# Reordering the value projections of the first two chunks around the start of the attention pass, with a new PSUM bank for one of them

A Trainium2 kernel in raw Bass, reviewed for correctness before it was run.

## The reference

~~~python
import numpy as np
import jax
import jax.numpy as jnp
def _softmax(x, axis=-1):
    return jax.nn.softmax(x, axis=axis)
def _gelu(x):
    return jax.nn.gelu(x, approximate=True)
def _silu(x):
    return jax.nn.silu(x)
def _sigmoid(x):
    return jax.nn.sigmoid(x)
def _layernorm(x, axis=-1, eps=1e-05):
    m = jnp.mean(x, axis=axis, keepdims=True)
    v = jnp.var(x, axis=axis, keepdims=True)
    return (x - m) / jnp.sqrt(v + eps)
def _scatter_add(tgt, idx, src, axis=0):
    return tgt.at[idx].add(src)
def _segment_sum(src, seg, n):
    return jax.ops.segment_sum(src, seg, n)
kernel_name = 'mk_seq_preln_d1_jaxref_r8_bb622b'
def setup_inputs(seed: int=0):
    np.random.seed(seed)
    _w = jnp.asarray
    def _L0_attn_setup():
        import jax, jax.numpy as jnp
        import numpy as np
        B, S, D, H = (4, 256, 128, 16)
        HD = D // H
        LN_EPS = 1e-05
        KERN_EPS = 1e-06
        def kernel_func(q, k):
            scores = jnp.einsum('bhqd,bhkd->bhqk', q, k) / jnp.sqrt(jnp.asarray(HD, q.dtype))
            w = jax.nn.relu(scores)
            return w / (jnp.sum(w, axis=-1, keepdims=True) + KERN_EPS)
        key = jax.random.key(seed)
        k1, k2, k3 = jax.random.split(key, 3)
        scale = 1.0 / np.sqrt(D)
        return {'x': jax.random.normal(k1, (B, S, D), dtype=jnp.float32), 'w_qkv': jax.random.normal(k2, (D, 3 * D), dtype=jnp.float32) * scale, 'w_out': jax.random.normal(k3, (D, D), dtype=jnp.float32) * scale, 'b_out': jnp.zeros((D,), dtype=jnp.float32), 'gamma': jnp.ones((D,), dtype=jnp.float32), 'beta': jnp.zeros((D,), dtype=jnp.float32)}
    _L0_attn_in = _L0_attn_setup()
    def _L0_ffn_setup():
        import jax, jax.numpy as jnp
        import numpy as np
        INPUT_SIZE = 128
        OUTPUT_SIZE = 128
        key = jax.random.key(seed)
        kx, kt, kp, ktn, kpn = jax.random.split(key, 5)
        x = jax.random.normal(kx, (8, 256, INPUT_SIZE), dtype=jnp.float32)
        theta = jax.random.normal(kt, (INPUT_SIZE, OUTPUT_SIZE), dtype=jnp.float32) * 0.02
        phi = jax.random.normal(kp, (INPUT_SIZE, OUTPUT_SIZE), dtype=jnp.float32) * 0.02
        theta_noise = jax.random.normal(ktn, (INPUT_SIZE, OUTPUT_SIZE), dtype=jnp.float32) * 0.01
        phi_noise = jax.random.normal(kpn, (INPUT_SIZE, OUTPUT_SIZE), dtype=jnp.float32) * 0.01
        return {'x': x, 'theta': theta, 'phi': phi, 'theta_noise': theta_noise, 'phi_noise': phi_noise}
    _L0_ffn_in = _L0_ffn_setup()
    _d = {'L0_attn_x': _L0_attn_in['x'], 'L0_attn_w_qkv': _L0_attn_in['w_qkv'], 'L0_attn_w_out': _L0_attn_in['w_out'], 'L0_attn_b_out': _L0_attn_in['b_out'], 'L0_attn_gamma': _L0_attn_in['gamma'], 'L0_attn_beta': _L0_attn_in['beta'], 'L0_ffn_theta': _L0_ffn_in['theta'], 'L0_ffn_phi': _L0_ffn_in['phi'], 'L0_ffn_theta_noise': _L0_ffn_in['theta_noise'], 'L0_ffn_phi_noise': _L0_ffn_in['phi_noise']}
    _x0 = _d['L0_attn_x']
    _d['L0_attn_x'] = jax.random.normal(jax.random.fold_in(jax.random.key(seed), 1), (1, 2048, 128), dtype=_x0.dtype)
    del _x0
    return _d
def reference(L0_attn_x, L0_attn_w_qkv, L0_attn_w_out, L0_attn_b_out, L0_attn_gamma, L0_attn_beta, L0_ffn_theta, L0_ffn_phi, L0_ffn_theta_noise, L0_ffn_phi_noise):
    def _L0_attn_ref(x, w_qkv, w_out, b_out, gamma, beta):
        import jax, jax.numpy as jnp
        import numpy as np
        B, S, D, H = (4, 256, 128, 16)
        HD = D // H
        LN_EPS = 1e-05
        KERN_EPS = 1e-06
        def kernel_func(q, k):
            scores = jnp.einsum('bhqd,bhkd->bhqk', q, k) / jnp.sqrt(jnp.asarray(HD, q.dtype))
            w = jax.nn.relu(scores)
            return w / (jnp.sum(w, axis=-1, keepdims=True) + KERN_EPS)
        Bx, Sx, _ = x.shape
        qkv = (x @ w_qkv).reshape(Bx, Sx, H, 3 * HD)
        q, k, v = jnp.split(qkv, 3, axis=-1)
        q = q.transpose(0, 2, 1, 3)
        k = k.transpose(0, 2, 1, 3)
        v = v.transpose(0, 2, 1, 3)
        attn = kernel_func(q, k)
        out = jnp.einsum('bhqk,bhkd->bhqd', attn, v)
        out = out.transpose(0, 2, 1, 3).reshape(Bx, Sx, D)
        out = out @ w_out + b_out
        y = x + out
        mu = jnp.mean(y, axis=-1, keepdims=True)
        var = jnp.var(y, axis=-1, keepdims=True)
        return (y - mu) * jax.lax.rsqrt(var + LN_EPS) * gamma + beta
    def _L0_ffn_ref(x, theta, phi, theta_noise, phi_noise):
        import jax, jax.numpy as jnp
        import numpy as np
        INPUT_SIZE = 128
        OUTPUT_SIZE = 128
        real = jnp.einsum('bti,io->bto', x, jnp.cos(theta + theta_noise))
        imag = jnp.einsum('bti,io->bto', x, jnp.sin(phi + phi_noise))
        return jnp.sqrt(real * real + imag * imag)
    x = L0_attn_x
    x = x + _L0_attn_ref(_layernorm(x, axis=-1), L0_attn_w_qkv, L0_attn_w_out, L0_attn_b_out, L0_attn_gamma, L0_attn_beta)
    x = x + _L0_ffn_ref(_layernorm(x, axis=-1), L0_ffn_theta, L0_ffn_phi, L0_ffn_theta_noise, L0_ffn_phi_noise)
    return x
_drawn_inputs = setup_inputs
def setup_inputs(seed=0):
    import zlib
    import numpy as np
    out = dict(_drawn_inputs(seed))
    spreads = {'L0_attn_b_out': (0.0, 0.1), 'L0_attn_gamma': (1.0, 0.2), 'L0_attn_beta': (0.0, 0.1)}
    factors = {'L0_ffn_theta': 8.0, 'L0_ffn_theta_noise': 8.0}
    for name, (base, spread) in spreads.items():
        noise = np.random.default_rng([zlib.crc32(name.encode()), seed]).standard_normal(out[name].shape)
        drawn = base * np.exp(spread * noise) if base else spread * noise
        out[name] = jnp.asarray(drawn.astype(out[name].dtype))
    for name, factor in factors.items():
        out[name] = (out[name] * factor).astype(out[name].dtype)
    return out
~~~

## The kernel before

This version passed the check below.

~~~python
import math
from contextlib import ExitStack
import concourse.bass as bass
from concourse import mybir
F32 = mybir.dt.float32
F32R = mybir.dt.float32r
ALU = mybir.AluOpType
ACT = mybir.ActivationFunctionType
P = 128
S, D, H = 2048, 128, 16
HD = D // H
NT = S // P
TPC = 4
NC = NT // TPC
CW = TPC * P
G = 4
HPG = H // G
VW = 32
STEPS = G * NT
W_STEPS = 4
WARM_UP = 12
PSUM_PAIRS = 3
LN_EPS = 1e-5
DEN_EPS = 1e-6 * math.sqrt(HD)
TWO_PI = 2 * math.pi
ROUND = 1.5 * 2.0**23
TWO_PI_PARTS = (6.28125, 0.0019340515136718750, TWO_PI - 6.28125 - 0.0019340515136718750)
PI_BELOW = 3.1415925
NORM_SEQ = 2
POST_SEQ = 6
class Own:
    def __init__(self, engine, sem, base=0):
        self.engine, self.sem, self.base, self.n = engine, sem, base, 0
    def __call__(self, instruction):
        self.n += 1
        instruction.then_inc(self.sem, 1)
        self.engine.wait_ge(self.sem, self.base + self.n)
def block_kernel(nc, x, w_qkv, w_out, b_out, gamma, beta, theta, phi, theta_noise, phi_noise, out):
    x_v = x.rearrange("o (p t) d -> p (o t) d", p=P)
    out_v = out.rearrange("o (p t) d -> p (o t) d", p=P)
    ctx = ExitStack()
    with ctx:
        def sb(name, shape, dt=F32):
            return ctx.enter_context(nc.sbuf_tensor(name, shape, dt))
        def sem(name):
            return ctx.enter_context(nc.semaphore(name))
        ident = sb("ident", [P, P])
        x_sb = sb("x_sb", [P, NT, D])
        xn = sb("xn", [P, NT, D])
        x_beta = sb("x_beta", [P, NT, D])
        xT = sb("xT", [P, NT * P])
        wqkv_sb = sb("wqkv_sb", [P, 3 * D])
        w3 = sb("w3", [P, 3, D])
        wout_sb = sb("wout_sb", [P, D])
        bout_b = sb("bout_b", [P, D])
        gamma_b = sb("gamma_b", [P, D])
        beta_b = sb("beta_b", [P, D])
        k_hi = sb("k_hi", [P, S], F32R)
        k_lo = sb("k_lo", [P, S], F32R)
        q_hi = sb("q_hi", [P, S], F32R)
        q_lo = sb("q_lo", [P, S], F32R)
        k_rep = sb("k_rep", [P, G, S], F32R)
        q_rep = sb("q_rep", [P, G, CW], F32R)
        v_sb = sb("v_sb", [P, NT, H, VW])
        w_buf = sb("w_buf", [P, W_STEPS, HPG, CW])
        pv_sb = sb("pv_sb", [P, CW])
        den = sb("den", [P, TPC, HPG])
        o_sb = sb("o_sb", [P, TPC, D])
        oT = sb("oT", [P, CW])
        y = sb("y", [P, TPC, D])
        z = sb("z", [P, TPC, D])
        x1 = sb("x1", [P, TPC, D])
        x1n = sb("x1n", [P, TPC, D])
        x1T = sb("x1T", [P, CW])
        sq = sb("sq", [P, 2, CW])
        x2 = sb("x2", [P, TPC, D])
        angles = sb("angles", [P, 4, D])
        turns = sb("turns", [P, 2, D])
        ffn_w = sb("ffn_w", [P, 2, D])
        stats = sb("stats", [P, NT, 6])
        mv = sb("mv", [P, NT, 2])
        inv_var = sb("inv_var", [P, NT])
        rstd = sb("rstd", [P, NT])
        stats_p = sb("stats_p", [P, TPC, 6])
        mv_p = sb("mv_p", [P, TPC, 2])
        iv_p = sb("iv_p", [P, TPC])
        spare = sb("spare", [P, 1])
        spare_act = sb("spare_act", [P, 1])
        rs_p = sb("rs_p", [P, TPC])
        sc = [ctx.enter_context(nc.psum_tensor(f"sc{i}", [P, 2, CW], F32)) for i in range(PSUM_PAIRS)]
        pv = [ctx.enter_context(nc.psum_tensor(f"pv{i}", [P, CW], F32)) for i in range(2)]
        xT_bank = [sc[0][:, 0, :], sc[0][:, 1, :], pv[1][:, :], pv[1][:, :]]
        k_bank = [sc[1][:, 0, :], sc[1][:, 1, :], pv[1][:, :], pv[1][:, :]]
        v_bank = [sc[2][:, 0, :], sc[2][:, 1, :], pv[1][:, :], pv[1][:, :]]
        q_bank = [pv[0][:, :], pv[0][:, :], pv[1][:, :], pv[0][:, :]]
        x_loaded = [sem(f"x_loaded{c}") for c in range(NC)]
        wqkv_loaded = sem("wqkv_loaded")
        consts_loaded = sem("consts_loaded")
        angles_loaded = sem("angles_loaded")
        ident_zero = sem("ident_zero")
        ident_ready = sem("ident_ready")
        w3_ready = sem("w3_ready")
        v_pad = sem("v_pad")
        ln_own = sem("ln_own")
        var_ready = sem("var_ready")
        rstd_ready = sem("rstd_ready")
        xn_ready = sem("xn_ready")
        xT_done = sem("xT_done")
        xT_ready = sem("xT_ready")
        k_done = sem("k_done")
        q_done = sem("q_done")
        v_done = sem("v_done")
        k_hi_ready = sem("k_hi_ready")
        k_lo_ready = sem("k_lo_ready")
        q_hi_ready = sem("q_hi_ready")
        q_lo_ready = sem("q_lo_ready")
        v_ready = sem("v_ready")
        k0_loaded = [sem(f"k0_loaded{c}") for c in range(NC)]
        k_loaded = [None] + [sem(f"k_loaded{g}") for g in range(1, G)]
        q_first = sem("q_first")
        q_loaded = [sem(f"q_loaded{g}") for g in range(G)]
        xb_ready = sem("xb_ready")
        trig_own = sem("trig_own")
        angles_ready = sem("angles_ready")
        ffn_w_ready = sem("ffn_w_ready")
        scores = [sem("scores_act"), sem("scores_dve")]
        relu = [sem("relu_act"), sem("relu_dve")]
        pv_done = sem("pv_done")
        pv_out = sem("pv_out")
        pvT_done = sem("pvT_done")
        norm_own = sem("norm_own")
        normed = sem("normed")
        oT_done = sem("oT_done")
        oT_ready = sem("oT_ready")
        proj_done = sem("proj_done")
        post_own = sem("post_own")
        y_ready = sem("y_ready")
        iv_ready = sem("iv_ready")
        rs_ready = sem("rs_ready")
        z_ready = sem("z_ready")
        z_own = sem("z_own")
        x1_ready = sem("x1_ready")
        x1n_ready = sem("x1n_ready")
        x1T_done = sem("x1T_done")
        x1T_ready = sem("x1T_ready")
        real_done = sem("real_done")
        imag_done = sem("imag_done")
        sq_ready = sem("sq_ready")
        sum_ready = sem("sum_ready")
        abs_ready = sem("abs_ready")
        x2_ready = sem("x2_ready")
        stored = sem("stored")
        def chunk(c):
            return bass.ds(c * TPC, TPC)
        def row(v, d):
            return v[:, :].unsqueeze(1).to_broadcast([P, d, D])
        with nc.Block() as block:
            @block.sync
            def _(sp):
                def replicate_q(c, g):
                    for j in range(4):
                        src = q_lo if j % 2 else q_hi
                        sp.dma_start(
                            q_rep[j:P:4, g, :].bitcast(F32),
                            src[32 * g:32 * g + 32, bass.ds(c * CW, CW)].bitcast(F32),
                        ).then_inc(q_loaded[g], 16)
                def replicate_k(g, lo, n, done, parts=range(4)):
                    for j in parts:
                        src = k_lo if j // 2 else k_hi
                        sp.dma_start(
                            k_rep[j:P:4, g, lo:lo + n].bitcast(F32),
                            src[32 * g:32 * g + 32, lo:lo + n].bitcast(F32),
                        ).then_inc(done, 16)
                def store(c):
                    sp.wait_ge(x2_ready, c + 1)
                    sp.dma_start(out_v[:, chunk(c), :], x2[:, :, :]).then_inc(stored, 16)
                def next_queries(c, g):
                    if isinstance(c, int):
                        sp.wait_ge(q_lo_ready, c + 2)
                    for s in scores:
                        sp.wait_ge(s, STEPS * c + NT * (g + 1))
                    replicate_q(c + 1, g)
                sp.dma_start(x_sb[:, 0:TPC, :], x_v[:, 0:TPC, :]).then_inc(x_loaded[0], 16)
                sp.dma_start(wqkv_sb[:, :], w_qkv).then_inc(wqkv_loaded, 16)
                for c in range(1, NC):
                    sp.dma_start(x_sb[:, chunk(c), :], x_v[:, chunk(c), :]).then_inc(x_loaded[c], 16)
                for dst, src in ((bout_b, b_out), (gamma_b, gamma), (beta_b, beta)):
                    sp.dma_start(dst[:, :], src.partition_broadcast(P)).then_inc(consts_loaded, 16)
                sp.dma_start(wout_sb[:, :], w_out).then_inc(consts_loaded, 16)
                for n, src in enumerate((theta, phi, theta_noise, phi_noise)):
                    sp.dma_start(angles[:, n, :], src).then_inc(angles_loaded, 16)
                for c in range(NC):
                    sp.wait_ge(k_hi_ready, c + 1)
                    replicate_k(0, c * CW, CW, k0_loaded[c], (0, 1))
                    sp.wait_ge(k_lo_ready, c + 1)
                    replicate_k(0, c * CW, CW, k0_loaded[c], (2, 3))
                    if c == 0:
                        sp.wait_ge(q_lo_ready, 1)
                        for j in (1, 3):
                            sp.dma_start(q_rep[j:P:4, 0, :].bitcast(F32),
                                         q_lo[0:32, 0:CW].bitcast(F32)).then_inc(q_loaded[0], 16)
                for g in range(1, G):
                    replicate_q(0, g)
                    replicate_k(g, 0, S, k_loaded[g])
                for g in range(G):
                    next_queries(0, g)
                with sp.Fori(1, NC - 1) as c:
                    next_queries(c, 0)
                    next_queries(c, 1)
                    store(c - 1)
                    next_queries(c, 2)
                    next_queries(c, 3)
                store(NC - 2)
                store(NC - 1)
                sp.wait_ge(stored, 16 * NC)
            @block.gpsimd
            def _(pool):
                nc.gpsimd.memset(ident[:, :], 0.0).then_inc(ident_zero, 1)
                pool.wait_ge(ident_zero, 1)
                nc.gpsimd.affine_select(out=ident[:, :], in_=ident[:, :], compare_op=ALU.not_equal, fill=1.0,
                                        base=0, pattern=[[-1, P]], channel_multiplier=1).then_inc(ident_ready, 1)
                pool.wait_ge(wqkv_loaded, 16)
                for n in range(3):
                    src = wqkv_sb[:, :].rearrange("p (h c d) -> p c h d", h=H, c=3)[:, n]
                    nc.gpsimd.tensor_copy(w3[:, n, :].rearrange("p (h d) -> p h d", h=H), src).then_inc(w3_ready, 1)
                for g in range(G):
                    heads = slice(HPG * g, HPG * (g + 1))
                    nc.gpsimd.memset(v_sb[:, :, heads, HD + 1:VW], 0.0).then_inc(v_pad, 1)
                    nc.gpsimd.memset(v_sb[:, :, heads, HD:HD + 1], 1.0).then_inc(v_pad, 1)
                    if g == 0:
                        pool.wait_ge(q_hi_ready, 1)
                        for j in (0, 2):
                            pool.dma_start(q_rep[j:P:4, 0, :].bitcast(F32),
                                           q_hi[0:32, 0:CW].bitcast(F32)).then_inc(q_first, 16)
                pool.wait_ge(consts_loaded, 64)
                pool.wait_ge(xn_ready, NC)
                pool.wait_ge(xT_done, NC)
                for c in range(NC):
                    nc.gpsimd.tensor_tensor(xn[:, chunk(c), :], xn[:, chunk(c), :], row(bout_b, TPC),
                                            ALU.add).then_inc(xb_ready, 1)
                    nc.gpsimd.tensor_tensor(x_beta[:, chunk(c), :], x_sb[:, chunk(c), :], row(beta_b, TPC),
                                            ALU.add).then_inc(xb_ready, 1)
                def post(c):
                    pool.wait_ge(z_ready, c + 1)
                    if not isinstance(c, int) or c > 0:
                        pool.wait_ge(x2_ready, c)
                    nc.gpsimd.tensor_tensor(y[:, :, :], z[:, :, :], row(gamma_b, TPC), ALU.mult).then_inc(z_own, 1)
                    pool.wait_ge(z_own, c + 1)
                    nc.gpsimd.tensor_tensor(x1[:, :, :], y[:, :, :], x_beta[:, chunk(c), :],
                                            ALU.add).then_inc(x1_ready, 1)
                    pool.wait_ge(sq_ready, 2 * c + 2)
                    nc.gpsimd.tensor_tensor(sq[:, 0, :], sq[:, 0, :], sq[:, 1, :], ALU.add).then_inc(sum_ready, 1)
                    pool.wait_ge(abs_ready, c + 1)
                    if not isinstance(c, int) or c > 0:
                        pool.wait_ge(stored, 16 * c)
                    nc.gpsimd.tensor_tensor(x2[:, :, :].rearrange("p t d -> p (t d)"), sq[:, 1, :],
                                            x1[:, :, :].rearrange("p t d -> p (t d)"),
                                            ALU.add).then_inc(x2_ready, 1)
                pool.wait_ge(xb_ready, 2 * NC)
                post(0)
                with pool.Fori(1, NC) as c:
                    post(c)
            @block.scalar
            def _(act):
                def root(c):
                    act.wait_ge(var_ready, c + 1)
                    nc.scalar.activation(rstd[:, chunk(c)], inv_var[:, chunk(c)], ACT.Sqrt).then_inc(rstd_ready, 1)
                def take_xT(c):
                    act.wait_ge(xT_done, c + 1)
                    nc.scalar.copy(xT[:, c * CW:(c + 1) * CW], xT_bank[c]).then_inc(xT_ready, 1)
                def take_k(c):
                    act.wait_ge(k_done, c + 1)
                    nc.scalar.copy(k_hi[:, c * CW:(c + 1) * CW], k_bank[c]).then_inc(k_hi_ready, 1)
                def take_q(c):
                    act.wait_ge(q_done, c + 1)
                    nc.scalar.copy(q_hi[:, c * CW:(c + 1) * CW], q_bank[c]).then_inc(q_hi_ready, 1)
                def take_v(c):
                    act.wait_ge(v_done, c + 1)
                    nc.scalar.copy(v_sb[:, chunk(c), :, 0:HD],
                                   v_bank[c].rearrange("p (t h d) -> p t h d", t=TPC, h=H)).then_inc(v_ready, 1)
                root(0)
                root(1)
                take_xT(0)
                take_k(0)
                take_q(0)
                root(2)
                take_xT(1)
                take_v(0)
                take_k(1)
                root(3)
                take_v(1)
                take_xT(2)
                def relu_step(c, s):
                    act.wait_ge(scores[0], STEPS * c + s + 1)
                    nc.scalar.activation(w_buf[:, s % W_STEPS, 0:2, :], sc[2 * s % PSUM_PAIRS][:, :, :],
                                         ACT.Relu).then_inc(relu[0], 1)
                def take_pv(m):
                    act.wait_ge(pv_done, m + 1)
                    if not isinstance(m, int) or m > 0:
                        act.wait_ge(pvT_done, m)
                    nc.scalar.copy(pv_sb[:, :], pv[1 if take_pv.odd else 0][:, :]).then_inc(pv_out, 1)
                def trig():
                    act.wait_ge(angles_ready, 1)
                    nc.scalar.activation(ffn_w[:, :, :], angles[:, 0:2, :], ACT.Sin).then_inc(ffn_w_ready, 1)
                def sqrt_table():
                    nc.scalar.activation(spare_act[:, :], rstd[:, 0:1], ACT.Sqrt)
                def take_oT(j):
                    act.wait_ge(oT_done, j + 1)
                    nc.scalar.copy(oT[:, :], pv[1][:, :]).then_inc(oT_ready, 1)
                def post_root(j, n):
                    act.wait_ge(iv_ready, 2 * j + n + 1)
                    nc.scalar.activation(rs_p[:, :], iv_p[:, :], ACT.Sqrt).then_inc(rs_ready, 1)
                def take_x1T(j):
                    act.wait_ge(x1T_done, j + 1)
                    nc.scalar.copy(x1T[:, :], pv[0][:, :]).then_inc(x1T_ready, 1)
                def square(j, n):
                    act.wait_ge((real_done, imag_done)[n], j + 1)
                    if n == 0 and (not isinstance(j, int) or j > 0):
                        act.wait_ge(x2_ready, j)
                    nc.scalar.activation(sq[:, n, :], pv[0][:, :], ACT.Square).then_inc(sq_ready, 1)
                def magnitude(j):
                    act.wait_ge(sum_ready, j + 1)
                    nc.scalar.activation(sq[:, 1, :], sq[:, 0, :], ACT.Sqrt).then_inc(abs_ready, 1)
                def after_pass(j):
                    return [((0, 6), lambda: take_oT(j)), ((0, 11), lambda: post_root(j, 0)),
                            ((1, 3), lambda: post_root(j, 1)), ((1, 8), lambda: take_x1T(j)),
                            ((1, 10), lambda: square(j, 0)), ((1, 12), lambda: square(j, 1)),
                            ((1, 14), lambda: magnitude(j))]
                def run_pass(c, hooks):
                    for g in range(G):
                        for k in range(NT):
                            relu_step(c, NT * g + k)
                            if k == 1 and not (isinstance(c, int) and c == 0 and g == 0):
                                take_pv.odd = g % 2 == 0
                                take_pv(G * c + g - 1)
                            for at, hook in hooks:
                                if at == (g, k):
                                    hook()
                run_pass(0, [((0, 1), lambda: take_xT(3)), ((0, 3), lambda: take_k(2)), ((0, 5), lambda: take_k(3)),
                             ((0, 7), lambda: take_v(2)), ((0, 9), lambda: take_v(3)),
                             ((1, 8), lambda: take_q(1)), ((2, 8), lambda: take_q(2)),
                             ((3, 8), lambda: take_q(3)), ((2, 12), trig), ((3, 3), sqrt_table)])
                with act.Fori(1, NC) as c:
                    run_pass(c, after_pass(c - 1))
                take_pv.odd = True
                take_pv(G * NC - 1)
                for _, hook in after_pass(NC - 1):
                    hook()
            @block.vector
            def _(dve):
                own = Own(dve, ln_own)
                def statistics(c):
                    dve.wait_ge(x_loaded[c], 16)
                    for t in range(c * TPC, (c + 1) * TPC):
                        last = nc.vector.bn_stats(stats[:, t, :], x_sb[:, t, :])
                    own(last)
                    for t in range(c * TPC, (c + 1) * TPC):
                        last = nc.vector.bn_aggr(mv[:, t, :], stats[:, t, :])
                    own(last)
                    own(nc.vector.tensor_scalar_add(inv_var[:, chunk(c)], mv[:, chunk(c), 1], LN_EPS))
                    nc.vector.reciprocal(inv_var[:, chunk(c)], inv_var[:, chunk(c)]).then_inc(var_ready, 1)
                def normalise_x(c):
                    dve.wait_ge(rstd_ready, c + 1)
                    for t in range(c * TPC, (c + 1) * TPC):
                        last = nc.vector.tensor_scalar(xn[:, t, :], x_sb[:, t, :], mv[:, t, 0:1], rstd[:, t:t + 1],
                                                       ALU.subtract, ALU.mult)
                    last.then_inc(xn_ready, 1)
                def low_part(lo, hi, hi_ready, lo_ready, c, bank):
                    cols = slice(c * CW, (c + 1) * CW)
                    dve.wait_ge(hi_ready, c + 1)
                    nc.vector.tensor_tensor(lo[:, cols], bank, hi[:, cols].bitcast(F32),
                                            ALU.subtract).then_inc(lo_ready, 1)
                def take_k(c):
                    low_part(k_lo, k_hi, k_hi_ready, k_lo_ready, c, k_bank[c])
                def take_q(c):
                    low_part(q_lo, q_hi, q_hi_ready, q_lo_ready, c, q_bank[c])
                statistics(0)
                normalise_x(0)
                statistics(1)
                normalise_x(1)
                statistics(2)
                take_k(0)
                take_q(0)
                normalise_x(2)
                take_k(1)
                statistics(3)
                normalise_x(3)
                def relu_step(c, s):
                    dve.wait_ge(scores[1], STEPS * c + s + 1)
                    nc.vector.tensor_scalar(w_buf[:, s % W_STEPS, 2:4, :], sc[(2 * s + 1) % PSUM_PAIRS][:, :, :],
                                            0.0, None, ALU.max).then_inc(relu[1], 1)
                def normalise(m, bank, g):
                    own = Own(dve, norm_own, NORM_SEQ * m)
                    pvT = bank[:, :].rearrange("p (t i v) -> p t i v", t=TPC, i=HPG)
                    dve.wait_ge(pvT_done, m + 1)
                    own(nc.vector.tensor_scalar_add(den[:, :, :], pvT[:, :, :, HD], DEN_EPS))
                    own(nc.vector.reciprocal(den[:, :, :], den[:, :, :]))
                    if g == 0 and not (isinstance(m, int) and m == 0):
                        dve.wait_ge(oT_done, m // G if isinstance(m, int) else normalise.chunk)
                    nc.vector.tensor_tensor(
                        o_sb[:, :, 32 * g:32 * g + 32].rearrange("p t (i d) -> p t i d", i=HPG),
                        pvT[:, :, :, 0:HD], den[:, :, :].unsqueeze(3).to_broadcast([P, TPC, HPG, HD]),
                        ALU.mult).then_inc(normed, 1)
                def trig_angles(own):
                    both = angles[:, 0:2, :]
                    def add_noise():
                        dve.wait_ge(angles_loaded, 64)
                        own(nc.vector.tensor_tensor(both, both, angles[:, 2:4, :], ALU.add))
                    def in_turns():
                        nc.vector.tensor_scalar(turns[:, 0, :], angles[:, 0, :], 1 / TWO_PI, 0.25, ALU.mult, ALU.add)
                        own(nc.vector.tensor_scalar(turns[:, 1, :], angles[:, 1, :], 1 / TWO_PI, None, ALU.mult))
                    def whole_turns():
                        own(nc.vector.tensor_scalar_add(turns[:, :, :], turns[:, :, :], ROUND))
                        own(nc.vector.tensor_scalar_add(turns[:, :, :], turns[:, :, :], -ROUND))
                    def subtract(part):
                        own(nc.vector.scalar_tensor_tensor(out=both, in0=turns[:, :, :], scalar=-part, in1=both,
                                                           op0=ALU.mult, op1=ALU.add))
                    def clamp():
                        own(nc.vector.tensor_scalar_add(angles[:, 0, :], angles[:, 0, :], math.pi / 2))
                        nc.vector.tensor_scalar(both, both, PI_BELOW, -PI_BELOW, ALU.min,
                                                ALU.max).then_inc(angles_ready, 1)
                    return [add_noise, in_turns, whole_turns,
                            *(lambda part=part: subtract(part) for part in TWO_PI_PARTS), clamp]
                class Post:
                    def __init__(self, j):
                        self.j = j
                        self.own = Own(dve, post_own, POST_SEQ * j)
                    def residual(self):
                        dve.wait_ge(proj_done, self.j + 1)
                        nc_y = nc.vector.tensor_tensor(y[:, :, :], pv[1][:, :].rearrange("p (t d) -> p t d", t=TPC),
                                                       xn[:, chunk(self.j), :], ALU.add)
                        nc_y.then_inc(y_ready, 1)
                        dve.wait_ge(y_ready, self.j + 1)
                    def stats(self, src):
                        for t in range(TPC):
                            last = nc.vector.bn_stats(stats_p[:, t, :], src[:, t, :])
                        self.own(last)
                    def second_stats(self):
                        dve.wait_ge(x1_ready, self.j + 1)
                        self.stats(x1)
                    def inverse(self):
                        nc.vector.memset(spare[:, :], 0.0)
                        for t in range(TPC):
                            last = nc.vector.bn_aggr(mv_p[:, t, :], stats_p[:, t, :])
                        self.own(last)
                        self.own(nc.vector.tensor_scalar_add(iv_p[:, :], mv_p[:, :, 1], LN_EPS))
                        nc.vector.reciprocal(iv_p[:, :], iv_p[:, :]).then_inc(iv_ready, 1)
                    def scale(self, dst, src, n, done, part):
                        if part == 0:
                            dve.wait_ge(rs_ready, 2 * self.j + n + 1)
                        for t in (2 * part, 2 * part + 1):
                            last = nc.vector.tensor_scalar(dst[:, t, :], src[:, t, :], mv_p[:, t, 0:1],
                                                           rs_p[:, t:t + 1], ALU.subtract, ALU.mult)
                        if part == 1:
                            last.then_inc(done, 1)
                def after_pass(j):
                    post = Post(j)
                    return [((0, 8), post.residual), ((0, 9), lambda: post.stats(y)), ((0, 10), post.inverse),
                            ((0, 12), lambda: post.scale(z, y, 0, z_ready, 0)),
                            ((0, 13), lambda: post.scale(z, y, 0, z_ready, 1)),
                            ((1, 1), post.second_stats), ((1, 2), post.inverse),
                            ((1, 5), lambda: post.scale(x1n, x1, 1, x1n_ready, 0)),
                            ((1, 6), lambda: post.scale(x1n, x1, 1, x1n_ready, 1))]
                def run_pass(c, hooks):
                    for g in range(G):
                        for k in range(NT):
                            relu_step(c, NT * g + k)
                            if k == 3 and not (isinstance(c, int) and c == 0 and g == 0):
                                normalise.chunk = c
                                normalise(G * c + g - 1, pv[(g + 1) % 2], (g - 1) % G)
                            for at, hook in hooks:
                                if at == (g, k):
                                    hook()
                own = Own(dve, trig_own)
                run_pass(0, [((0, 3), lambda: take_k(2)), ((0, 5), lambda: take_k(3)),
                             ((1, 8), lambda: take_q(1)), ((2, 8), lambda: take_q(2)),
                             ((3, 8), lambda: take_q(3))]
                         + [((1 + n // 8, 9 + n % 8 if n < 7 else n - 7), part)
                            for n, part in enumerate(trig_angles(own))])
                dve.wait_ge(xb_ready, 2 * NC)
                with dve.Fori(1, NC) as c:
                    run_pass(c, after_pass(c - 1))
                normalise(G * NC - 1, pv[1], G - 1)
                for _, hook in after_pass(NC - 1):
                    hook()
            @block.tensor
            def _(pe):
                def transpose_x(c):
                    pe.wait_ge(xn_ready, c + 1)
                    if c == 3:
                        pe.wait_ge(xT_ready, 3)
                    for t in range(TPC):
                        last = nc.tensor.transpose(xT_bank[c][:, t * P:(t + 1) * P], xn[:, c * TPC + t, :],
                                                   ident[:, :])
                    last.then_inc(xT_done, 1)
                def project_k(c):
                    if c == 2:
                        pe.wait_ge(xT_ready, 4)
                    elif c == 3:
                        pe.wait_ge(k_hi_ready, 3)
                        pe.wait_ge(k_lo_ready, 3)
                    else:
                        pe.wait_ge(xT_ready, c + 1)
                    nc.tensor.matmul(k_bank[c], w3[:, 1, :], xT[:, c * CW:(c + 1) * CW], start=True,
                                     stop=True).then_inc(k_done, 1)
                def project_q(c):
                    if c > 0:
                        pe.wait_ge(normed, c)
                    nc.tensor.matmul(q_bank[c], w3[:, 0, :], xT[:, c * CW:(c + 1) * CW], start=True,
                                     stop=True).then_inc(q_done, 1)
                def project_v(c):
                    if c == 2:
                        pe.wait_ge(k_hi_ready, 4)
                        pe.wait_ge(k_lo_ready, 4)
                    elif c == 3:
                        pe.wait_ge(v_ready, 3)
                    for t in range(TPC):
                        last = nc.tensor.matmul(v_bank[c][:, t * P:(t + 1) * P],
                                                xT[:, (c * TPC + t) * P:(c * TPC + t + 1) * P], w3[:, 2, :],
                                                start=True, stop=True)
                    last.then_inc(v_done, 1)
                def warm_up(n):
                    for _ in range(n):
                        nc.tensor.matmul(pv[0][:, 0:P], ident[:, :], ident[:, :], start=True, stop=True)
                pe.wait_ge(ident_ready, 1)
                warm_up(WARM_UP)
                transpose_x(0)
                pe.wait_ge(w3_ready, 3)
                project_k(0)
                project_q(0)
                project_v(0)
                transpose_x(1)
                project_k(1)
                project_v(1)
                transpose_x(2)
                pe.wait_ge(q_lo_ready, 1)
                warm_up(WARM_UP // 2)
                def score_step(c, s):
                    g, k = divmod(s, NT)
                    first = isinstance(c, int) and c == 0
                    if k == 0:
                        if first and g == 0:
                            pe.wait_ge(q_first, 32)
                            pe.wait_ge(q_loaded[0], 32)
                        else:
                            pe.wait_ge(q_loaded[g], 64 * (c + 1) - (32 if g == 0 else 0))
                    if first and g == 0 and k % TPC == 0:
                        pe.wait_ge(k0_loaded[k // TPC], 64)
                    if first and g > 0 and k == 0:
                        pe.wait_ge(k_loaded[g], 64)
                    for half in range(2):
                        pair = 2 * s + half
                        buf = pair % PSUM_PAIRS
                        if pair >= PSUM_PAIRS:
                            user, back = pair - PSUM_PAIRS, 0
                        else:
                            user, back = next(p for p in range(2 * STEPS - 1, 0, -1) if p % PSUM_PAIRS == buf), 1
                        if not (first and back):
                            pe.wait_ge(relu[user % 2], STEPS * (c - back) + user // 2 + 1)
                        elif buf == 0:
                            pe.wait_ge(xT_ready, 2)
                        elif buf == 1:
                            pe.wait_ge(k_hi_ready, 2)
                            pe.wait_ge(k_lo_ready, 2)
                        else:
                            pe.wait_ge(v_ready, 2)
                        for i in (2 * half, 2 * half + 1):
                            rows = slice(32 * i, 32 * i + 32)
                            last = nc.tensor.matmul(sc[buf][:, i % 2, :], k_rep[rows, g, k * P:(k + 1) * P],
                                                    q_rep[rows, g, :], start=True, stop=True)
                        last.then_inc(scores[half], 1)
                def value_step(c, s):
                    g, k = divmod(s, NT)
                    first = isinstance(c, int) and c == 0
                    bank = pv[g % 2]
                    if k == 0:
                        if first:
                            pe.wait_ge(v_pad, 2 * (g + 1))
                        if not first or g >= 2:
                            pe.wait_ge(normed, G * c + g - 1)
                        if first and g == 0:
                            pe.wait_ge(q_hi_ready, 1)
                            pe.wait_ge(q_lo_ready, 1)
                        if first and g == 1:
                            pe.wait_ge(v_ready, NC)
                        if first and g >= 2:
                            pe.wait_ge(q_lo_ready, g)
                        if not first and g == 0:
                            pe.wait_ge(q_lo_ready, NC)
                        if not first and g == 1:
                            pe.wait_ge(y_ready, c)
                        if not first and g == 2:
                            pe.wait_ge(sq_ready, 2 * c)
                    if first and g == 0 and k % TPC == 0:
                        pe.wait_ge(v_ready, k // TPC + 1)
                    for i in range(HPG):
                        if i % 2 == 0:
                            pe.wait_ge(relu[i // 2], STEPS * c + s + 1)
                        last = nc.tensor.matmul(bank[32 * i:32 * i + 32, :], v_sb[:, k, HPG * g + i, :],
                                                w_buf[:, s % W_STEPS, i, :], start=(k == 0), stop=(k == NT - 1))
                    if k == NT - 1:
                        last.then_inc(pv_done, 1)
                def transpose_tiles(bank, src, done):
                    for t in range(TPC):
                        last = nc.tensor.transpose(bank[:, t * P:(t + 1) * P], src(t), ident[:, :])
                    last.then_inc(done, 1)
                def transpose_pv(m, bank):
                    pe.wait_ge(pv_out, m + 1)
                    transpose_tiles(bank, lambda t: pv_sb[:, t * P:(t + 1) * P], pvT_done)
                def transpose_o(j):
                    pe.wait_ge(normed, G * j + G)
                    transpose_tiles(pv[1], lambda t: o_sb[:, t, :], oT_done)
                def project_out(j):
                    pe.wait_ge(oT_ready, j + 1)
                    for t in range(TPC):
                        last = nc.tensor.matmul(pv[1][:, t * P:(t + 1) * P], oT[:, t * P:(t + 1) * P], wout_sb[:, :],
                                                start=True, stop=True)
                    last.then_inc(proj_done, 1)
                def transpose_x1(j, last_chunk=False):
                    pe.wait_ge(x1n_ready, j + 1)
                    pe.wait_ge(normed, G * j + G + (0 if last_chunk else 1))
                    transpose_tiles(pv[0], lambda t: x1n[:, t, :], x1T_done)
                def ffn(j, n, done):
                    if n == 0:
                        pe.wait_ge(x1T_ready, j + 1)
                    else:
                        pe.wait_ge(sq_ready, 2 * j + 1)
                    for t in range(TPC):
                        last = nc.tensor.matmul(pv[0][:, t * P:(t + 1) * P], x1T[:, t * P:(t + 1) * P],
                                                ffn_w[:, n, :], start=True, stop=True)
                    last.then_inc(done, 1)
                def after_pass(j, last_chunk=False):
                    return [((0, 5), lambda: transpose_o(j)), ((0, 7), lambda: project_out(j)),
                            ((1, 7), lambda: transpose_x1(j, last_chunk)), ((1, 9), lambda: ffn(j, 0, real_done)),
                            ((1, 11), lambda: ffn(j, 1, imag_done))]
                def run_pass(c, hooks):
                    for s in range(STEPS):
                        score_step(c, s)
                        if s == 0:
                            if not (isinstance(c, int) and c == 0):
                                value_step(c - 1, STEPS - 1)
                            continue
                        g, k = divmod(s - 1, NT)
                        if k == 2 and not (isinstance(c, int) and c == 0 and g == 0):
                            transpose_pv(G * c + g - 1, pv[(g + 1) % 2])
                        for at, hook in hooks:
                            if at == (g, k):
                                hook()
                        value_step(c, s - 1)
                run_pass(0, [((0, 0), lambda: transpose_x(3)), ((0, 2), lambda: project_k(2)),
                             ((0, 4), lambda: project_k(3)), ((0, 6), lambda: project_v(2)),
                             ((0, 8), lambda: project_v(3))]
                         + [((c, 7), lambda c=c: project_q(c)) for c in range(1, NC)])
                pe.wait_ge(consts_loaded, 64)
                pe.wait_ge(ffn_w_ready, 1)
                with pe.Fori(1, NC) as c:
                    run_pass(c, after_pass(c - 1))
                value_step(NC - 1, STEPS - 1)
                transpose_pv(G * NC - 1, pv[1])
                for _, hook in after_pass(NC - 1, True):
                    hook()
_INS = ["x", "w_qkv", "w_out", "b_out", "gamma", "beta", "theta", "phi", "theta_noise", "phi_noise"]
def kernel(**inputs):
    import numpy as np
    import concourse.bacc as bacc
    from concourse.bass_utils import run_bass_kernel_spmd
    nc = bacc.Bacc("TRN2", target_bir_lowering=False, num_devices=1)
    arrays, args = {}, []
    for name in _INS:
        full = ("L0_attn_" if name in _INS[:6] else "L0_ffn_") + name
        a = np.ascontiguousarray(inputs[full])
        arrays[f"{name}_dram"] = a
        args.append(nc.dram_tensor(f"{name}_dram", a.shape, mybir.dt.from_np(a.dtype), kind="ExternalInput").ap())
    args.append(nc.dram_tensor("out_dram", (1, S, D), F32, kind="ExternalOutput").ap())
    block_kernel(nc, *args)
    r = run_bass_kernel_spmd(nc, [arrays], core_ids=[0])
    return r.results[0]["out_dram"]
~~~

## The change

The rewrite shortens the path to the first score step. The value projection of chunk 0 moves behind the key projection of chunk 1, and the value projection of chunk 1 moves behind the first score step, where TensorE would otherwise wait for the first relu. Chunk 1's values now go through `pv[0]`, so `sc[2]` is free as soon as chunk 0's values have been copied out. The ScalarE copy of chunk 1's values moves behind the first relu step, and the waits are adjusted to match.

~~~diff
--- before.py
+++ after.py
@@ -90,9 +90,9 @@
         sc = [ctx.enter_context(nc.psum_tensor(f"sc{i}", [P, 2, CW], F32)) for i in range(PSUM_PAIRS)]
         pv = [ctx.enter_context(nc.psum_tensor(f"pv{i}", [P, CW], F32)) for i in range(2)]
         xT_bank = [sc[0][:, 0, :], sc[0][:, 1, :], pv[1][:, :], pv[1][:, :]]
         k_bank = [sc[1][:, 0, :], sc[1][:, 1, :], pv[1][:, :], pv[1][:, :]]
-        v_bank = [sc[2][:, 0, :], sc[2][:, 1, :], pv[1][:, :], pv[1][:, :]]
+        v_bank = [sc[2][:, 0, :], pv[0][:, :], pv[1][:, :], pv[1][:, :]]
         q_bank = [pv[0][:, :], pv[0][:, :], pv[1][:, :], pv[0][:, :]]
         x_loaded = [sem(f"x_loaded{c}") for c in range(NC)]
         wqkv_loaded = sem("wqkv_loaded")
         consts_loaded = sem("consts_loaded")
@@ -287,9 +287,8 @@
                 take_xT(1)
                 take_v(0)
                 take_k(1)
                 root(3)
-                take_v(1)
                 take_xT(2)
                 def relu_step(c, s):
                     act.wait_ge(scores[0], STEPS * c + s + 1)
                     nc.scalar.activation(w_buf[:, s % W_STEPS, 0:2, :], sc[2 * s % PSUM_PAIRS][:, :, :],
@@ -335,9 +334,9 @@
                                 take_pv(G * c + g - 1)
                             for at, hook in hooks:
                                 if at == (g, k):
                                     hook()
-                run_pass(0, [((0, 1), lambda: take_xT(3)), ((0, 3), lambda: take_k(2)), ((0, 5), lambda: take_k(3)),
+                run_pass(0, [((0, 0), lambda: take_v(1)), ((0, 1), lambda: take_xT(3)), ((0, 3), lambda: take_k(2)), ((0, 5), lambda: take_k(3)),
                              ((0, 7), lambda: take_v(2)), ((0, 9), lambda: take_v(3)),
                              ((1, 8), lambda: take_q(1)), ((2, 8), lambda: take_q(2)),
                              ((3, 8), lambda: take_q(3)), ((2, 12), trig), ((3, 3), sqrt_table)])
                 with act.Fori(1, NC) as c:
@@ -527,12 +526,11 @@
                 transpose_x(0)
                 pe.wait_ge(w3_ready, 3)
                 project_k(0)
                 project_q(0)
-                project_v(0)
                 transpose_x(1)
                 project_k(1)
-                project_v(1)
+                project_v(0)
                 transpose_x(2)
                 pe.wait_ge(q_lo_ready, 1)
                 warm_up(WARM_UP // 2)
                 def score_step(c, s):
@@ -562,9 +560,9 @@
                         elif buf == 1:
                             pe.wait_ge(k_hi_ready, 2)
                             pe.wait_ge(k_lo_ready, 2)
                         else:
-                            pe.wait_ge(v_ready, 2)
+                            pe.wait_ge(v_ready, 1)
                         for i in (2 * half, 2 * half + 1):
                             rows = slice(32 * i, 32 * i + 32)
                             last = nc.tensor.matmul(sc[buf][:, i % 2, :], k_rep[rows, g, k * P:(k + 1) * P],
                                                     q_rep[rows, g, :], start=True, stop=True)
@@ -577,11 +575,8 @@
                         if first:
                             pe.wait_ge(v_pad, 2 * (g + 1))
                         if not first or g >= 2:
                             pe.wait_ge(normed, G * c + g - 1)
-                        if first and g == 0:
-                            pe.wait_ge(q_hi_ready, 1)
-                            pe.wait_ge(q_lo_ready, 1)
                         if first and g == 1:
                             pe.wait_ge(v_ready, NC)
                         if first and g >= 2:
                             pe.wait_ge(q_lo_ready, g)
@@ -591,9 +586,9 @@
                             pe.wait_ge(y_ready, c)
                         if not first and g == 2:
                             pe.wait_ge(sq_ready, 2 * c)
                     if first and g == 0 and k % TPC == 0:
-                        pe.wait_ge(v_ready, k // TPC + 1)
+                        pe.wait_ge(v_ready, max(2, k // TPC + 1))
                     for i in range(HPG):
                         if i % 2 == 0:
                             pe.wait_ge(relu[i // 2], STEPS * c + s + 1)
                         last = nc.tensor.matmul(bank[32 * i:32 * i + 32, :], v_sb[:, k, HPG * g + i, :],
@@ -636,9 +631,11 @@
                 def run_pass(c, hooks):
                     for s in range(STEPS):
                         score_step(c, s)
                         if s == 0:
-                            if not (isinstance(c, int) and c == 0):
+                            if isinstance(c, int) and c == 0:
+                                project_v(1)
+                            else:
                                 value_step(c - 1, STEPS - 1)
                             continue
                         g, k = divmod(s - 1, NT)
                         if k == 2 and not (isinstance(c, int) and c == 0 and g == 0):
~~~

## The check

The check is the build for the chip, then a run in the instruction-level simulator with its race detector on. The run must end, and the outputs must be finite and agree with the reference within bounds. The ways it can end:

A. it passes
B. a data race: two accesses to the same memory (SBUF, PSUM or DRAM) that nothing orders, a PSUM bank conflict among them
C. a semaphore race: a wait that different increments can meet, or an increment or clear that is not ordered with a wait and can change what the wait sees
D. deadlock or hang: instructions wait on each other for ever, whether the build finds the cycle, the simulator stops, or the run times out
E. NaN or inf turns up in an output or on the way
F. wrong values: finite, but they differ from the reference by more than the check allows
G. a read of memory that was never written or still holds another tile's data, or an access out of bounds
H. the build refuses the kernel: no space, an operand or instruction that the hardware rules do not allow, or a check of the builder such as low-precision accumulation
I. the chip stops the program with an error

## The review, before the run

**`pv[0]`, the bank with a new user.** Its uses in order are:
- the first `warm_up`;
- `project_q(0)`, read by ScalarE in `take_q(0)` and by VectorE in `low_part`;
- the second `warm_up`;
- `project_v(1)`, read by ScalarE in `take_v(1)`;
- `value_step(0, 0)`.

The second `warm_up` follows `pe.wait_ge(q_lo_ready, 1)`. VectorE raises that semaphore only after `dve.wait_ge(hi_ready, c + 1)` and its own read, so it covers both readers of q. `project_v(1)` comes later on the same engine and inherits that order. The deleted waits on `q_hi_ready` and `q_lo_ready` in `value_step` were therefore redundant.

The next overwrite is `value_step(0, 0)` with `start=True`. It waits `v_ready >= max(2, 0 // 4 + 1) = 2`. ScalarE alone raises `v_ready`, in order 0, 1, 2, 3, so the value 2 means that `take_v(1)` has finished reading `pv[0]`. Without the `max` this would be a race; with it the order is closed. The later users of `pv[0]`, such as `project_q(1)` behind `normed`, are unchanged.

**`sc[2]`.** Only `v_bank[0] = sc[2][:, 0, :]` uses it before the scores. Pair 2 in `score_step(0, 1)` waits `v_ready >= 1`, which is the end of `take_v(0)`. The second half has no earlier user any more, so 1 is enough. The score matmuls fill both halves with `start=True`.

**Operands of the moved projections.** `project_v(0)` reads xT chunk 0, covered by the `xT_ready >= 1` wait in `project_k(0)`. `project_v(1)` has no wait of its own. It reads xT columns 512 to 1023, and `project_k(1)` earlier on TensorE waited `xT_ready >= 2`. `w3_ready >= 3` was also waited for earlier. Neither xT nor w3 is written again in those ranges.

**Counts.** `v_done` still rises four times in the order 0, 1, 2, 3, matching `act.wait_ge(v_done, c + 1)`. `take_v(1)` is called once, in hook (0, 0) of pass 0. `project_v(1)` is issued once, in the `s == 0` branch for integer `c == 0`. The Fori passes still take the `value_step(c - 1, STEPS - 1)` branch. Group 1 still waits `v_ready >= NC`.

**Deadlock, start-up.** `take_v(0)` now needs `project_v(0)`, which sits behind `project_k(1)`. That needs `take_xT(1)`, which ScalarE issues before `take_v(0)`. `take_k(1)` follows `take_v(0)` and needs nothing further. VectorE's `take_k(1)`, then `statistics(3)`, then `root(3)` still resolve in that order. `take_xT(2)` needs `transpose_x(2)`, which TensorE issues before the scores.

**Deadlock, first steps.** `score_step(0, 0)` needs `xT_ready` 2, `k_hi_ready` and `k_lo_ready` 2, and the replicated q and k. None of these depends on `take_v(1)`. ScalarE then runs `relu_step(0, 0)` and waits `v_done >= 2`. TensorE reaches that directly after `score_step(0, 0)`, with no wait between. `score_step(0, 1)` needs `v_ready >= 1` and `relu[0] >= 1`, both produced without it. `transpose_x(3)` needs `xT_ready >= 3`, which ScalarE raises before its first relu. `value_step(0, 0)` then gets `v_ready` 2. There is no cycle.

**Bank conflicts.** While ScalarE reads `pv[0]` in `take_v(1)`, TensorE can be writing `sc[2]`, `sc[0]` or `pv[1]`. `pv[1]` is guarded by `xT_ready >= 3`. VectorE reads `sc[1]`. All of these are different banks; three double-bank tensors and two single ones make exactly eight.

**v_sb.** The Pool memsets and the ScalarE copies still touch disjoint columns. The reads are covered by `v_pad` and `v_ready`; k = 4 waits 2, k = 8 waits 3, k = 12 waits 4.

**Shapes and numerics.** `pv[0][:, :]` has the same [128, 512] fp32 shape as the other entries of `v_bank`. The arithmetic is unchanged. Four `start=True` matmuls into disjoint columns of one bank is the pattern that `project_v` already used.

**Least trusted place:** the reuse of `pv[0]` with two waits removed, since it rests on the order through VectorE and on the `max(2, …)` wait. Both close on inspection, and the old second `warm_up` already relied on the first.

A 92%, B 3%, C 1%, D 2%, E 0.3%, F 0.7%, G 0.5%, H 0.4%, I 0.1%

Forecast: A

## The result

The version passed the check.

## Which parts matter

Each of these was run through the same check:

- the change without its part at lines 566 to 566 (from `pe.wait_ge(v_ready, 2)`) of the kernel before: passed the check
- the change without its part at lines 581 to 583 (from `if first and g == 0:`) of the kernel before: passed the check
- the change without its part at lines 595 to 640 (from `pe.wait_ge(v_ready, k // TPC + 1)`) of the kernel before: deadlocked ("DeadlockException: Deadlock detected! / simulate(): machine quiescent with 68 timeline(s) still parked — deadlock: /   core 0 I-1603: parked on DeviceAcquire { device: Engine { engine: PE, component: WAIT_STAGE }, role: OTHER, parts: DeviceParts { mask: 65535, mode: 0 } }")

## Why

The change holds because each access it moved is ordered by a wait that was kept or rewritten.

**`pv[0]` before `project_v(1)`.**
- The earlier readers of this bank are `take_q(0)` on ScalarE and `low_part` on VectorE. TensorE passes `pe.wait_ge(q_lo_ready, 1)` before the second `warm_up`. VectorE raises that semaphore after its own read, and only after `dve.wait_ge(hi_ready, c + 1)`, so both readers are done.
- `project_v(1)` comes later on TensorE. The two waits deleted from `value_step` asked for the same thing again.
- The run that kept those waits passed, and so did the full change without them. They are not needed here and they cause no cycle.

**`pv[0]` after `project_v(1)`.** The next writer is `value_step(0, 0)`.
- Its wait is `max(2, k // TPC + 1)`, which is 2 at k = 0. ScalarE alone raises `v_ready`, in chunk order, so 2 means that `take_v(1)` has read the bank.
- With 1 in its place, the `relu` waits would cover only the relus of step 0. `take_v(1)` is issued after ScalarE's relu, so nothing would order its read before the accumulation's write. That would be a race. This slip alone was not run.

**`sc[2]`.** Chunk 0's values are now its only user before the scores, so pair 2 needs only `take_v(0)`, and `pe.wait_ge(v_ready, 1)` is enough.
- The run that kept 2 there also passed. The stricter wait still resolves, because `project_v(1)` stands before `score_step(0, 1)` in TensorE's order and ScalarE reaches `take_v(1)` after its first relu.
- The looser value is therefore not what makes the check pass.

**`project_v(1)` itself.** It carries no wait. Its xT columns are covered by the `xT_ready` wait of 2 in `project_k(1)`, and w3 by `pe.wait_ge(w3_ready, 3)`. Both come earlier on the same engine.

**The call in the `s == 0` branch.** The run without lines 595 to 640 has no `project_v(1)` at all, because the prologue call is gone too. By reading, the stall forms as follows.
- ScalarE's order is relu of step 0, `take_v(1)`, relu of step 1. `take_v(1)` waits for `v_done` of 2, and `project_v(0)` has given only 1.
- TensorE's order is score steps 0 and 1, `value_step(0, 0)`, score step 2, and much later `project_v(2)` at hook (0, 6). That hook would be the next increment of `v_done`.
- In score step 2 the second half is pair 5, in buffer 2, last used by pair 2. It waits for `relu[0]` of 2, the relu of step 1.
- ScalarE holds that relu behind `take_v(1)`. TensorE holds the missing increment behind score step 2. Each waits for the other.

The deadlock message fits this: it shows an instruction parked on PE's wait stage, but names no semaphore.

**What is not settled.** That run dropped the `max(2, …)` and the call together, so it shows nothing about the `max` by itself. No run measures whether the new order is faster.

## On a chip

The simulator pass says nothing about time, so whether the moved projections shorten the start on a chip is open; nothing shown measures it. Handing `pv[0]` between TensorE and ScalarE without overlap matters on silicon, because the Trainium skill's PSUM page says two engines accessing the same bank and quadrant at once raise an error and can corrupt data. By the code, the `v_done` and `v_ready` waits keep the two apart.

## The review in hindsight

The forecast was right. The deciding step was following `pv[0]` user by user and finding both ends closed: `q_lo_ready` before the second `warm_up`, and `max(2, 0 // 4 + 1) = 2` before `value_step(0, 0)`. Calling the deleted q waits redundant is borne out, since the kernel passes with them and without them.

The deadlock walk also picked the right point. It noted that ScalarE waits for `v_done` of 2 and that TensorE reaches `project_v(1)` directly after `score_step(0, 0)`. The left-out run, which issued no `project_v(1)` at all, deadlocked, by the reading above at this point.

One small gap is in the bank paragraph. It lists "VectorE reads `sc[1]`" during `take_v(1)`, but VectorE's relu of step 1 uses buffer (2·1 + 1) mod 3 = 0 and may overlap too. That is still not `pv[0]`, so the conclusion stands.

## What to carry to other kernels

When a stage moves to another PSUM bank, list every user of that bank in order, and check that the wait before the bank's next write counts that user's reader as well. A counting wait written for the old bank may be one too low for the new one.

When a producer is moved into a pipelined loop, lay its consumer's engine beside it in code order. The run that lost the producer's call deadlocked; by reading, the consumer blocked the relu that the producing engine needed to go on.

Before dropping a wait, check that an earlier wait on the same engine already implies it, and that any use of the memory by another engine that has come in between is covered by a wait before the next write. Here the kernel passed with the dropped waits and without them.
